# A change to a kernel

A Trainium2 kernel in Tile. Each change is traced through the code before it is run; then its result is given, and at the end why.

## The reference

~~~python
import numpy as np
import jax
import jax.numpy as jnp
def _softmax(x, axis=-1):
    return jax.nn.softmax(x, axis=axis)
def _gelu(x):
    return jax.nn.gelu(x, approximate=True)
def _silu(x):
    return jax.nn.silu(x)
def _sigmoid(x):
    return jax.nn.sigmoid(x)
def _layernorm(x, axis=-1, eps=1e-05):
    m = jnp.mean(x, axis=axis, keepdims=True)
    v = jnp.var(x, axis=axis, keepdims=True)
    return (x - m) / jnp.sqrt(v + eps)
def _scatter_add(tgt, idx, src, axis=0):
    return tgt.at[idx].add(src)
def _segment_sum(src, seg, n):
    return jax.ops.segment_sum(src, seg, n)
kernel_name = 'mk_gnn_resnorm_d1_gnn_r16_c835c6'
def setup_inputs(seed: int=0):
    np.random.seed(seed)
    _w = jnp.asarray
    def _rec_inputs():
        import jax
        import jax.numpy as jnp
        _gk = jax.random.key(seed)
        x = -0.0006008 + 1.001 * jax.random.normal(jax.random.fold_in(_gk, 1), (6250, 256), jnp.float32)
        src = jax.random.randint(jax.random.fold_in(_gk, 2), (100000,), 0, 6250, jnp.int32)
        dst = jnp.minimum((6250 * jax.random.uniform(jax.random.fold_in(_gk, 3), (100000,)) ** 2.0).astype(jnp.int32), 99999)
        _o = jnp.argsort(dst, stable=True)
        src = src[_o]
        dst = dst[_o]
        edge_attr_32 = 0.000398968 + 1.00027 * jax.random.normal(jax.random.fold_in(_gk, 11), (100000, 32), jnp.float32)
        edge_type_3 = jax.random.randint(jax.random.fold_in(_gk, 13), (100000,), 0, 3, jnp.int32)
        return (x, src, dst, edge_attr_32, edge_type_3)
    x, src, dst, edge_attr_32, edge_type_3 = _rec_inputs()
    def _L0_gnn_setup():
        import jax, jax.numpy as jnp
        import numpy as np
        N_NODES = 625
        N_EDGES = 10000
        D = 256
        NUM_REL = 3
        NUM_DISTS = 32
        N_LAYERS = 3
        def _gcn_forward(x, edge_index, edge_type, edge_attr, weights, roots, biases, edge_w, edge_b):
            n = x.shape[0]
            src, dst = (edge_index[0], edge_index[1])
            ew = edge_attr @ edge_w + edge_b
            rel_masks = [(edge_type == i).astype(x.dtype) for i in range(NUM_REL)]
            inv_cnt = [1.0 / jnp.maximum(jax.ops.segment_sum(m, dst, num_segments=n), 1.0) for m in rel_masks]
            for l in range(N_LAYERS):
                residual = x
                msg = jax.nn.relu(x[src] * ew)
                out = jnp.zeros((n, D), dtype=x.dtype)
                for i in range(NUM_REL):
                    h = jax.ops.segment_sum(msg * rel_masks[i][:, None], dst, num_segments=n)
                    h = h * inv_cnt[i][:, None]
                    out = out + h @ weights[l, i]
                out = out + x @ roots[l] + biases[l]
                x = residual + jax.nn.relu(out)
            return x
        key = jax.random.key(seed)
        ks = jax.random.split(key, 12)
        s = 1.0 / np.sqrt(D)
        inp = {'x': jax.random.normal(ks[0], (N_NODES, D), dtype=jnp.float32), 'edge_index': jax.random.randint(ks[1], (2, N_EDGES), 0, N_NODES, dtype=jnp.int32), 'edge_type': jax.random.randint(ks[2], (N_EDGES,), 0, NUM_REL, dtype=jnp.int32), 'edge_attr': jax.random.normal(ks[3], (N_EDGES, NUM_DISTS), dtype=jnp.float32), 'weights': jax.random.normal(ks[4], (N_LAYERS, NUM_REL, D, D), dtype=jnp.float32) * s, 'roots': jax.random.normal(ks[5], (N_LAYERS, D, D), dtype=jnp.float32) * s, 'biases': jax.random.normal(ks[6], (N_LAYERS, D), dtype=jnp.float32) * 0.01, 'edge_w': jax.random.normal(ks[7], (NUM_DISTS, D), dtype=jnp.float32) * (1.0 / np.sqrt(NUM_DISTS)), 'edge_b': jax.random.normal(ks[8], (D,), dtype=jnp.float32) * 0.01}
        return inp
    _L0_gnn_all = _L0_gnn_setup()
    _L0_gnn_in = {k: v for k, v in _L0_gnn_all.items() if k in ('weights', 'roots', 'biases', 'edge_w', 'edge_b')}
    del _L0_gnn_all
    return {'x': x, 'src': src, 'dst': dst, 'edge_attr_32': edge_attr_32, 'edge_type_3': edge_type_3, 'L0_gnn_weights': _L0_gnn_in['weights'], 'L0_gnn_roots': _L0_gnn_in['roots'], 'L0_gnn_biases': _L0_gnn_in['biases'], 'L0_gnn_edge_w': _L0_gnn_in['edge_w'], 'L0_gnn_edge_b': _L0_gnn_in['edge_b']}
def reference(x, src, dst, edge_attr_32, edge_type_3, L0_gnn_weights, L0_gnn_roots, L0_gnn_biases, L0_gnn_edge_w, L0_gnn_edge_b):
    import jax
    import jax.numpy as jnp
    def _L0_gnn_ref(x, edge_index, edge_type, edge_attr, weights, roots, biases, edge_w, edge_b):
        import jax, jax.numpy as jnp
        import numpy as np
        N_NODES = 625
        N_EDGES = 10000
        D = 256
        NUM_REL = 3
        NUM_DISTS = 32
        N_LAYERS = 3
        def _gcn_forward(x, edge_index, edge_type, edge_attr, weights, roots, biases, edge_w, edge_b):
            n = x.shape[0]
            src, dst = (edge_index[0], edge_index[1])
            ew = edge_attr @ edge_w + edge_b
            rel_masks = [(edge_type == i).astype(x.dtype) for i in range(NUM_REL)]
            inv_cnt = [1.0 / jnp.maximum(jax.ops.segment_sum(m, dst, num_segments=n), 1.0) for m in rel_masks]
            for l in range(N_LAYERS):
                residual = x
                msg = jax.nn.relu(x[src] * ew)
                out = jnp.zeros((n, D), dtype=x.dtype)
                for i in range(NUM_REL):
                    h = jax.ops.segment_sum(msg * rel_masks[i][:, None], dst, num_segments=n)
                    h = h * inv_cnt[i][:, None]
                    out = out + h @ weights[l, i]
                out = out + x @ roots[l] + biases[l]
                x = residual + jax.nn.relu(out)
            return x
        return _gcn_forward(x, edge_index, edge_type, edge_attr, weights, roots, biases, edge_w, edge_b)
    edge_index = jnp.stack([src, dst])
    x = _layernorm(x + _L0_gnn_ref(x, edge_index, edge_type_3, edge_attr_32, L0_gnn_weights, L0_gnn_roots, L0_gnn_biases, L0_gnn_edge_w, L0_gnn_edge_b), axis=-1)
    return x
_drawn_inputs = setup_inputs
def setup_inputs(seed=0):
    import zlib
    import numpy as np
    out = dict(_drawn_inputs(seed))
    spreads = {}
    factors = {'L0_gnn_biases': 8.0, 'L0_gnn_edge_b': 8.0}
    for name, (base, spread) in spreads.items():
        noise = np.random.default_rng([zlib.crc32(name.encode()), seed]).standard_normal(out[name].shape)
        drawn = base * np.exp(spread * noise) if base else spread * noise
        out[name] = jnp.asarray(drawn.astype(out[name].dtype))
    for name, factor in factors.items():
        out[name] = (out[name] * factor).astype(out[name].dtype)
    return out
~~~

## The kernel

This version passes the check below.

~~~python
from contextlib import ExitStack
import concourse.bass as bass
import concourse.tile as tile
from concourse import mybir
from concourse.masks import make_identity
from concourse._compat import with_exitstack
F32 = mybir.dt.float32
BF = mybir.dt.bfloat16
I32 = mybir.dt.int32
AF = mybir.ActivationFunctionType
ALU = mybir.AluOpType
AX = mybir.AxisListType
PSUM = bass.MemoryType.PSUM
DRAM = bass.MemoryType.DRAM
EPS = 1e-5
def split_edges(n_edges):
    for p in range(128, 0, -1):
        if n_edges % p == 0:
            return p, n_edges // p
@with_exitstack
def kernel_body(
    ctx: ExitStack,
    tc: tile.TileContext,
    x: bass.AP,
    src: bass.AP,
    dst: bass.AP,
    edge_attr: bass.AP,
    edge_type: bass.AP,
    weights: bass.AP,
    roots: bass.AP,
    biases: bass.AP,
    edge_w: bass.AP,
    edge_b: bass.AP,
    out: bass.AP,
):
    nc = tc.nc
    P = 128
    N, D = x.shape
    E, A = edge_attr.shape
    L, R = weights.shape[:2]
    NT = (N + P - 1) // P
    NP = NT * P
    K = R * NP
    HI = K // P
    NLAST = N - (NT - 1) * P
    EP, ET = split_edges(E)
    S = P - 1
    T = 4 * ((E // S + 1 + 3) // 4)
    ROWS = T * S + 1
    A1 = A + 1
    W = A + 3
    PAD = float(K + 1)
    DC = D // P
    NB = (R + 1) * DC
    const = ctx.enter_context(tc.tile_pool(name="const", bufs=1))
    dram = ctx.enter_context(tc.tile_pool(name="dram", bufs=1, space=DRAM))
    table = dram.tile([ROWS, W], F32, name="table")
    attr_t = dram.tile([A1, T * P], F32, name="attr_t")
    sums = dram.tile([K, D], F32, name="sums")
    x_mid = [dram.tile([N, D], F32, name=f"x_mid{l}") for l in range(L - 1)]
    def unordered(ins, group, reason):
        tc.declare_no_dep(ins.ins, group=group, reason=reason)
        tc.add_to_no_dep_group(group, ins.ins)
    def after_all(ins, earlier):
        for e in earlier:
            tc.add_manual_dep(ins.ins, e.ins.name, mybir.DependencyInfo(
                mybir.DependencyClass.Sync, mybir.DependencyReason.DATA))
    ident = const.tile([P, P], F32, name="ident")
    make_identity(nc, ident)
    ident_b = const.tile([P, P], BF, name="ident_b")
    nc.vector.tensor_copy(ident_b, ident)
    iota_f = const.tile([P, P], F32, name="iota_f")
    nc.gpsimd.iota(iota_f, pattern=[[1, P]], base=0, channel_multiplier=0,
                   allow_small_or_imprecise_dtypes=True)
    rel = const.tile([P, P], F32, name="rel")
    nc.gpsimd.iota(rel, pattern=[[1, P]], base=0, channel_multiplier=-1,
                   allow_small_or_imprecise_dtypes=True)
    row_f = const.tile([P, 1], F32, name="row_f")
    nc.gpsimd.iota(row_f, pattern=[[1, 1]], base=0, channel_multiplier=1,
                   allow_small_or_imprecise_dtypes=True)
    before = const.tile([P, P], F32, name="before")
    nc.vector.tensor_scalar(before, rel, 0.0, None, op0=ALU.is_gt)
    after = const.tile([P, P], F32, name="after")
    nc.vector.tensor_scalar(after, rel, 0.0, None, op0=ALU.is_lt)
    shift = const.tile([P, P], F32, name="shift")
    nc.vector.tensor_scalar(shift, rel, 1.0, None, op0=ALU.is_equal)
    ones = const.tile([P, P], F32, name="ones")
    nc.vector.memset(ones, 1.0)
    b_sb = const.tile([1, L, D], F32, name="b_sb")
    nc.scalar.dma_start(b_sb, biases[None, :, :])
    ew_sb = const.tile([A1, D], F32, name="ew_sb")
    nc.scalar.dma_start(ew_sb[:A, :], edge_w)
    nc.scalar.dma_start(ew_sb[A:A1, :], edge_b[None, :])
    x0 = const.tile([P, NT, D], F32, name="x0")
    nc.vector.memset(x0[:, NT - 1, :], 0.0)
    if NT > 1:
        nc.scalar.dma_start(x0[:, :NT - 1, :],
                            x[:(NT - 1) * P, :].rearrange("(c p) d -> p c d", p=P))
    nc.scalar.dma_start(x0[:NLAST, NT - 1, :], x[(NT - 1) * P:, :])
    inv = const.tile([P, HI], F32, name="inv")
    src_i = const.tile([P, T], I32, name="src_i")
    seg = const.tile([P, T], F32, name="seg")
    row_i = const.tile([P, T], I32, name="row_i")
    GA = 8
    with tc.tile_pool(name="keys", bufs=1) as keys, tc.tile_pool(name="hot", bufs=3) as hot, \
            tc.tile_pool(name="hist", bufs=1, space=PSUM) as hist_p:
        zero = keys.tile([P, 2048], F32, name="zero")
        nc.gpsimd.memset(zero, 0.0)
        zeroed = []
        flat = sums.rearrange("(p a) d -> p (a d)", p=P)
        width = K * D // P
        for c0 in range(0, width, 2048):
            c1 = min(width, c0 + 2048)
            zeroed.append(nc.sync.dma_start(flat[:, c0:c1], zero[:, :c1 - c0]))
        pad = keys.tile([P, W], F32, name="pad")
        nc.vector.memset(pad, 0.0)
        nc.vector.memset(pad[:, A1:A1 + 1], PAD)
        nc.sync.dma_start(table[0:1, :], pad[:1, :])
        for r0 in range(E + 1, ROWS, P):
            r1 = min(ROWS, r0 + P)
            nc.sync.dma_start(table[r0:r1, :], pad[:r1 - r0, :])
        dst_i = keys.tile([EP, ET], I32, name="dst_i")
        nc.sync.dma_start(dst_i, dst.rearrange("(p t) -> p t", p=EP))
        typ_i = keys.tile([EP, ET], I32, name="typ_i")
        nc.sync.dma_start(typ_i, edge_type.rearrange("(p t) -> p t", p=EP))
        src_e = keys.tile([EP, ET], I32, name="src_e")
        nc.sync.dma_start(src_e, src.rearrange("(p t) -> p t", p=EP))
        lo_i = keys.tile([EP, ET], I32, name="lo_i")
        nc.vector.tensor_scalar(lo_i, dst_i, P - 1, None, op0=ALU.bitwise_and)
        hi_i = keys.tile([EP, ET], I32, name="hi_i")
        nc.vector.tensor_scalar(hi_i, dst_i, 7, None, op0=ALU.arith_shift_right)
        lo = keys.tile([EP, ET], BF, name="lo")
        nc.vector.tensor_copy(lo, lo_i)
        hi = keys.tile([EP, ET], BF, name="hi")
        nc.vector.scalar_tensor_tensor(hi, typ_i, float(NT), hi_i, op0=ALU.mult, op1=ALU.add)
        meta = keys.tile([EP, ET, 3], F32, name="meta")
        nc.vector.memset(meta[:, :, 0], 1.0)
        key = keys.tile([EP, ET], F32, name="key")
        nc.vector.scalar_tensor_tensor(key, typ_i, float(NP), dst_i, op0=ALU.mult, op1=ALU.add)
        nc.vector.tensor_scalar(meta[:, :, 1], key, 1.0, None, op0=ALU.add)
        nc.vector.tensor_copy(meta[:, :, 2], src_e)
        iota_b = keys.tile([P, HI if HI > P else P], BF, name="iota_b")
        nc.gpsimd.iota(iota_b, pattern=[[1, iota_b.shape[1]]], base=0, channel_multiplier=0,
                       allow_small_or_imprecise_dtypes=True)
        before_b = keys.tile([P, P], BF, name="before_b")
        nc.vector.tensor_copy(before_b, before)
        def one_hots(t0, g):
            oh_lo = hot.tile([EP, GA, P], BF, name="oh_lo")
            nc.vector.tensor_tensor(oh_lo[:, :g], iota_b[:EP, None, :P].to_broadcast([EP, g, P]),
                                    lo[:, t0:t0 + g, None].to_broadcast([EP, g, P]), op=ALU.is_equal)
            oh_hi = hot.tile([EP, GA, HI], BF, name="oh_hi")
            nc.vector.tensor_tensor(oh_hi[:, :g], iota_b[:EP, None, :HI].to_broadcast([EP, g, HI]),
                                    hi[:, t0:t0 + g, None].to_broadcast([EP, g, HI]), op=ALU.is_equal)
            return oh_lo, oh_hi
        count_p = hist_p.tile([P, HI], F32, name="count_p")
        for t0 in range(0, ET, GA):
            g = min(GA, ET - t0)
            oh_lo, oh_hi = one_hots(t0, g)
            for i in range(g):
                nc.tensor.matmul(count_p, oh_lo[:, i, :], oh_hi[:, i, :],
                                 start=(t0 + i == 0), stop=(t0 + i == ET - 1))
        count = keys.tile([P, HI], F32, name="count")
        nc.vector.tensor_copy(count, count_p)
        least1 = keys.tile([P, HI], F32, name="least1")
        nc.vector.tensor_scalar(least1, count, 1.0, None, op0=ALU.max)
        nc.vector.reciprocal(inv, least1)
        run_a = keys.tile([P, HI], F32, name="run_a")
        run_b = keys.tile([P, HI], F32, name="run_b")
        nc.vector.memset(run_a[:, 0:1], 0.0)
        nc.vector.tensor_copy(run_a[:, 1:], count[:, :HI - 1])
        cur, nxt, step = run_a, run_b, 1
        while step < HI:
            nc.vector.tensor_copy(nxt[:, :step], cur[:, :step])
            nc.vector.tensor_add(nxt[:, step:], cur[:, step:], cur[:, :HI - step])
            cur, nxt, step = nxt, cur, 2 * step
        first_p = hist_p.tile([P, HI], F32, name="first_p")
        nc.tensor.matmul(first_p, before, count, start=True, stop=False)
        nc.tensor.matmul(first_p, ones, cur, start=False, stop=True)
        first = keys.tile([P, HI], F32, name="first")
        nc.vector.tensor_copy(first, first_p)
        used_p = hist_p.tile([P, HI], F32, name="used_p")
        nc.tensor.matmul(used_p, ident, first, start=True, stop=False, skip_group_check=True)
        place = keys.tile([EP, ET], F32, name="place")
        puts = []
        place_i = keys.tile([EP, ET], I32, name="place_i")
        with tc.tile_pool(name="rank", bufs=3) as rank, \
                tc.tile_pool(name="rank_p", bufs=2, space=PSUM) as rank_p:
            for t0 in range(0, ET, GA):
                g = min(GA, ET - t0)
                rec = rank.tile([EP, GA, W], F32, name="rec", bufs=4)
                nc.sync.dma_start(rec[:, :g, :A],
                                  edge_attr.rearrange("(p t) a -> p t a", p=EP)[:, t0:t0 + g, :])
                nc.scalar.activation(rec[:, :g, A:], meta[:, t0:t0 + g, :], AF.Copy)
                oh_lo, oh_hi = one_hots(t0, g)
                for h0 in range(0, g, 4):
                    h = min(4, g - h0)
                    row_p = rank_p.tile([P, 4, P], F32, name="row_p")
                    for i in range(h):
                        c = t0 + h0 + i
                        nc.tensor.matmul(row_p[:, i, :EP], lo[:, c:c + 1].to_broadcast([EP, P]),
                                         ident_b[:EP, :EP], start=True, stop=True)
                    lo_t = rank.tile([P, 4, P], F32, name="lo_t")
                    nc.vector.tensor_scalar(lo_t[:, :h, :EP], row_p[:, :h, :EP], row_f, None,
                                            op0=ALU.is_equal)
                    same = rank.tile([EP, 4, P], BF, name="same")
                    nc.vector.tensor_tensor(
                        same[:, :h, :EP], row_p[:EP, :h, :EP],
                        lo[:, t0 + h0:t0 + h0 + h, None].to_broadcast([EP, h, EP]), op=ALU.is_equal)
                    nc.vector.tensor_mul(same[:, :h, :EP], same[:, :h, :EP],
                                         before_b[:EP, None, :EP].to_broadcast([EP, h, EP]))
                    for i0 in range(0, h, 2):
                        n = min(2, h - i0)
                        at_p = rank_p.tile([EP, 2, HI], F32, name="at_p")
                        for i in range(i0, i0 + n):
                            used = rank.tile([P, HI], F32, name="used", bufs=4)
                            nc.scalar.activation(used, used_p, AF.Copy)
                            j = h0 + i
                            nc.tensor.matmul(used_p, oh_lo[:, j, :], oh_hi[:, j, :], start=False,
                                             stop=(t0 + j == ET - 1), skip_group_check=True)
                            nc.tensor.matmul(at_p[:, i - i0, :], lo_t[:, i, :EP], used,
                                             start=True, stop=False)
                            nc.tensor.matmul(at_p[:, i - i0, :], same[:, i, :EP], oh_hi[:, j, :],
                                             start=False, stop=True)
                        mine = rank.tile([EP, 2, HI], F32, name="mine")
                        j = h0 + i0
                        nc.vector.tensor_mul(mine[:, :n], at_p[:, :n], oh_hi[:, j:j + n, :])
                        nc.vector.tensor_reduce(place[:, t0 + j:t0 + j + n], mine[:, :n], AX.X, ALU.add)
                nc.vector.tensor_scalar(place_i[:, t0:t0 + g], place[:, t0:t0 + g], 1.0, None, op0=ALU.add)
                for i in range(g):
                    put = nc.gpsimd.indirect_dma_start(
                        out=table[:, :],
                        out_offset=bass.IndirectOffsetOnAxis(ap=place_i[:, t0 + i:t0 + i + 1], axis=0),
                        in_=rec[:, i, :], in_offset=None)
                    unordered(put, "table", "each edge has a row of its own")
                    puts.append(put)
    with tc.tile_pool(name="prep1", bufs=1) as prep1, tc.tile_pool(name="prep", bufs=3) as prep, \
            tc.tile_pool(name="prep_p", bufs=2, space=PSUM) as prep_p:
        key1 = prep1.tile([P, T], F32, name="key1")
        for t0 in range(0, T, GA):
            g = min(GA, T - t0)
            rec = prep.tile([P, GA, W], F32, name="rec_s")
            got = nc.sync.dma_start(rec[:, :g, :], bass.AP(
                tensor=table.tensor, offset=table.offset + t0 * S * W, ap=[[W, P], [S * W, g], [1, W]]))
            after_all(got, puts)
            nc.vector.tensor_copy(key1[:, t0:t0 + g], rec[:, :g, A1])
            nc.vector.tensor_copy(src_i[:, t0:t0 + g], rec[:, :g, A1 + 1])
            turned = prep.tile([A1, GA, P], F32, name="turned")
            for h0 in range(0, g, 4):
                h = min(4, g - h0)
                turn_p = prep_p.tile([A1, 4, P], F32, name="turn_p")
                for i in range(h):
                    nc.tensor.transpose(turn_p[:, i, :], rec[:, h0 + i, :A1], ident)
                nc.scalar.activation(turned[:, h0:h0 + h, :], turn_p[:, :h, :], AF.Copy)
            nc.scalar.dma_start(attr_t[:, t0 * P:(t0 + g) * P],
                                turned[:, :g, :].rearrange("a g p -> a (g p)"))
        begins = prep1.tile([P, T, 2], F32, name="begins")
        for c0 in range(0, T, 512):
            c1 = min(T, c0 + 512)
            prev_p = prep_p.tile([P, 512], F32, name="prev_p")
            nc.tensor.matmul(prev_p[:, :c1 - c0], shift, key1[:, c0:c1], start=True, stop=True)
            nc.vector.tensor_tensor(begins[:, c0:c1, 0], key1[:, c0:c1], prev_p[:, :c1 - c0],
                                    op=ALU.not_equal)
            seg_p = prep_p.tile([P, 512], F32, name="prev_p")
            nc.tensor.matmul(seg_p[:, :c1 - c0], after, begins[:, c0:c1, 0], start=True, stop=True)
            nc.vector.tensor_copy(seg[:, c0:c1], seg_p[:, :c1 - c0])
        nc.vector.tensor_mul(begins[:, :, 1], begins[:, :, 0], key1)
        nowhere = prep1.tile([P, 1], F32, name="nowhere")
        nc.vector.tensor_scalar(nowhere, row_f, PAD, None, op0=ALU.add)
        minus = prep1.tile([P, 1], F32, name="minus")
        nc.vector.tensor_scalar(minus, nowhere, 1.0, -1.0, op0=ALU.add, op1=ALU.mult)
        done = prep1.tile([P, 1], F32, name="done")
        nc.vector.tensor_scalar(done, row_f, 0.0, None, op0=ALU.is_gt)
        for c0 in range(0, T, 200):
            c1 = min(T, c0 + 200)
            to_p = prep_p.tile([P, 200, 2], F32, name="to_p")
            for t0 in range(c0, c1, 4):
                h = min(4, c1 - t0)
                oh = prep.tile([P, 4, P], F32, name="oh_seg")
                nc.vector.tensor_tensor(oh[:, :h], iota_f[:, None, :].to_broadcast([P, h, P]),
                                        seg[:, t0:t0 + h, None].to_broadcast([P, h, P]), op=ALU.is_equal)
                for i in range(h):
                    nc.tensor.matmul(to_p[:, t0 + i - c0, :], oh[:, i, :], begins[:, t0 + i, :],
                                     start=True, stop=True)
            to = prep.tile([P, 200, 2], F32, name="to")
            nc.vector.tensor_copy(to[:, :c1 - c0], to_p[:, :c1 - c0])
            row_s = prep.tile([P, 200], F32, name="row_s")
            nc.vector.scalar_tensor_tensor(row_s[:, :c1 - c0], to[:, :c1 - c0, 0], minus,
                                           to[:, :c1 - c0, 1], op0=ALU.mult, op1=ALU.add)
            nc.vector.tensor_scalar(row_i[:, c0:c1], row_s[:, :c1 - c0], done, nowhere,
                                    op0=ALU.mult, op1=ALU.add)
    state = ctx.enter_context(tc.tile_pool(name="state", bufs=1))
    x_sb = state.tile([P, NT, D], F32, name="x_sb")
    edge = ctx.enter_context(tc.tile_pool(name="edge", bufs=3))
    wpool = ctx.enter_context(tc.tile_pool(name="wpool", bufs=2))
    node = ctx.enter_context(tc.tile_pool(name="node", bufs=2))
    eps = const.tile([P, 1], F32, name="eps")
    nc.vector.memset(eps, EPS)
    def edge_phase(l, x_rows, readers):
        with tc.tile_pool(name=f"edge_p{l}", bufs=3, space=PSUM) as edge_p:
            last, puts = None, []
            for t0 in range(0, T, 2):
                if t0 % GA == 0:
                    g = min(GA, T - t0)
                    at = edge.tile([A1, GA, P], F32, name="at")
                    nc.sync.dma_start(at[:, :g, :].rearrange("a g p -> a (g p)"),
                                      attr_t[:, t0 * P:(t0 + g) * P])
                xs = edge.tile([P, 2, D], F32, name="xs", bufs=6)
                ew_p = edge_p.tile([P, 2, D], F32, name="ew_p")
                for i in range(2):
                    t = t0 + i
                    nc.gpsimd.indirect_dma_start(
                        out=xs[:, i, :], out_offset=None, in_=x_rows[:, :],
                        in_offset=bass.IndirectOffsetOnAxis(ap=src_i[:, t:t + 1], axis=0))
                    nc.tensor.matmul(ew_p[:, i, :], at[:, t % GA, :], ew_sb, start=True, stop=True)
                oh = edge.tile([P, 2, P], F32, name="oh")
                nc.vector.tensor_tensor(oh, iota_f[:, None, :].to_broadcast([P, 2, P]),
                                        seg[:, t0:t0 + 2, None].to_broadcast([P, 2, P]), op=ALU.is_equal)
                prod = edge.tile([P, 2, D], F32, name="prod")
                nc.vector.tensor_mul(prod, ew_p, xs)
                msg = edge.tile([P, 2, D], F32, name="msg")
                nc.scalar.activation(msg, prod, AF.Relu)
                sum_p = edge_p.tile([P, 2, D], F32, name="sum_p")
                for i in range(2):
                    if last is None:
                        nc.vector.memset(msg[0:1, 0, :], 0.0)
                    else:
                        nc.vector.tensor_copy(msg[0:1, i, :], last)
                    nc.tensor.matmul(sum_p[:, i, :], oh[:, i, :], msg[:, i, :], start=True, stop=True)
                    last = sum_p[0:1, i, :]
                res = edge.tile([P, 2, D], F32, name="res", bufs=4)
                nc.scalar.activation(res, sum_p, AF.Copy)
                for i in range(2):
                    put = nc.gpsimd.indirect_dma_start(
                        out=sums[:, :],
                        out_offset=bass.IndirectOffsetOnAxis(ap=row_i[:, t0 + i:t0 + i + 1], axis=0),
                        in_=res[:, i, :], in_offset=None, bounds_check=K - 1, oob_is_err=False)
                    unordered(put, f"sums{l}", "each segment has a row of its own")
                    after_all(put, readers)
                    puts.append(put)
        return puts
    def load_weights(l):
        w_sb = wpool.tile([P, NB, D], F32, name="w_sb")
        nc.scalar.dma_start(w_sb[:, :R * DC, :], weights[l].rearrange("r (c p) e -> p (r c) e", p=P))
        nc.scalar.dma_start(w_sb[:, R * DC:, :], roots[l].rearrange("(c p) e -> p c e", p=P))
        return w_sb
    def node_phase(l, w_sb, x_in, x_out, puts):
        loads = []
        rows = sums.rearrange("(r c p) d -> c p r d", r=R, p=P)
        with tc.tile_pool(name=f"node_p{l}", bufs=2, space=PSUM) as node_p:
            for c in range(NT):
                n = P if c < NT - 1 else NLAST
                h = node.tile([P, R, D], F32, name="h", bufs=3)
                loads.append(nc.sync.dma_start(h, rows[c]))
                after_all(loads[-1], puts)
                hs = node.tile([P, R, D], F32, name="hs")
                nc.vector.tensor_mul(hs, h, inv[:, c::NT, None].to_broadcast([P, R, D]))
                t_p = node_p.tile([P, NB, P], F32, name="t_p")
                for k in range(NB):
                    r, d = divmod(k, DC)
                    block = hs[:, r, d * P:(d + 1) * P] if r < R else x_in[:, c, d * P:(d + 1) * P]
                    nc.tensor.transpose(t_p[:, k, :], block, ident)
                t_s = node.tile([P, NB, P], F32, name="t_s")
                nc.scalar.activation(t_s[:, :NB // 2], t_p[:, :NB // 2], AF.Copy)
                nc.vector.tensor_copy(t_s[:, NB // 2:], t_p[:, NB // 2:])
                o_p = node_p.tile([P, D], F32, name="o_p")
                for k in range(NB):
                    nc.tensor.matmul(o_p, t_s[:, k, :], w_sb[:, k, :], start=(k == 0), stop=False)
                nc.tensor.matmul(o_p, ones[0:1, :], b_sb[:, l, :], start=False, stop=True)
                nc.vector.scalar_tensor_tensor(x_sb[:, c, :], o_p, 0.0, x_in[:, c, :],
                                               op0=ALU.max, op1=ALU.add)
                if x_out is not None:
                    nc.scalar.dma_start(x_out[c * P:c * P + n, :], x_sb[:n, c, :])
                    continue
                y = node.tile([P, D], F32, name="y")
                nc.vector.tensor_add(y, x_sb[:, c, :], x0[:, c, :])
                stats = node.tile([P, nc.vector.BN_STATS_DIM], F32, name="stats")
                nc.vector.bn_stats(stats, y)
                mv = node.tile([P, nc.vector.BN_AGGR_DIM], F32, name="mv")
                nc.vector.bn_aggr(mv, stats)
                std = node.tile([P, 1], F32, name="std")
                nc.scalar.activation(std, mv[:, 1:2], AF.Sqrt, bias=eps)
                rstd = node.tile([P, 1], F32, name="rstd")
                nc.vector.reciprocal(rstd, std)
                o_s = node.tile([P, D], F32, name="o_s", bufs=3)
                nc.vector.tensor_scalar(o_s, y, mv[:, 0:1], rstd, op0=ALU.subtract, op1=ALU.mult)
                nc.sync.dma_start(out[c * P:c * P + n, :], o_s[:n, :])
        return loads
    readers = zeroed
    for l in range(L):
        w_sb = load_weights(l)
        puts = edge_phase(l, x if l == 0 else x_mid[l - 1], readers)
        readers = node_phase(l, w_sb, x0 if l == 0 else x_sb, x_mid[l] if l < L - 1 else None, puts)
_INS = ['x', 'src', 'dst', 'edge_attr_32', 'edge_type_3', 'L0_gnn_weights', 'L0_gnn_roots',
        'L0_gnn_biases', 'L0_gnn_edge_w', 'L0_gnn_edge_b']
def kernel(**inputs):
    import numpy as _np
    import concourse.bacc as _bacc
    import concourse.tile as _tile
    from concourse import mybir as _mybir
    from concourse.bass_utils import run_bass_kernel_spmd as _run
    nc = _bacc.Bacc("TRN2", target_bir_lowering=False, num_devices=1)
    arrays, args = {}, []
    for name in _INS:
        a = _np.ascontiguousarray(inputs[name])
        arrays[f"in_{name}_dram"] = a
        args.append(nc.dram_tensor(f"in_{name}_dram", a.shape, _mybir.dt.from_np(a.dtype),
                                   kind="ExternalInput").ap())
    shape = tuple(inputs["x"].shape)
    args.append(nc.dram_tensor("out_0_dram", shape, _mybir.dt.float32, kind="ExternalOutput").ap())
    with _tile.TileContext(nc) as tc:
        kernel_body(tc, *args)
    r = _run(nc, [arrays], core_ids=[0])
    return r.results[0]["out_0_dram"]
~~~

## The check

Each version is built for the chip and then run in the instruction-level simulator with its race detector on. The run must end, and the outputs must be finite and agree with the reference within bounds. A version can fail by a data race, a semaphore race, a deadlock, NaN or inf, wrong values, a read of memory that it has not written, or a refusal by the build. The simulator fills memory that was never written with NaN and refuses most reads of bytes that still belong to an earlier tile. Tile gives a tile its slot at its first write; tiles of one tag take their slots in the order in which the code first writes them, while other ready work may be reordered; a deadlock over slots is found when the kernel is built. The race detector takes semaphore waits and drains, with what follows from them, as order. Queue order serves between TensorE's matmuls and transposes, except in the row-tile case below; on another engine it does not order a compute instruction's write after an earlier compute instruction's read, whatever the distance. It also counts as data races, when nothing orders them, two engines on one PSUM bank and 32-partition quadrant, reads included; two matmuls from different row tiles of one tiling mode into one bank and quadrant; and two Pool instructions in which different Q7 cores both read or both write the same 16 partitions, the cores being counted from each operand's start partition. A wait on an engine's compute instruction covers its earlier compute instructions. Most reads of SBUF or PSUM bytes last written under another tensor's name are refused, padding included.

## Change 1, to the kernel above

~~~diff
--- before.py
+++ after.py
@@ -18,7 +18,7 @@
         if n_edges % p == 0:
             return p, n_edges // p
 @with_exitstack
-def kernel_body(
+def general_path(
     ctx: ExitStack,
     tc: tile.TileContext,
     x: bass.AP,
@@ -291,7 +291,7 @@
     state = ctx.enter_context(tc.tile_pool(name="state", bufs=1))
     x_sb = state.tile([P, NT, D], F32, name="x_sb")
     edge = ctx.enter_context(tc.tile_pool(name="edge", bufs=3))
-    wpool = ctx.enter_context(tc.tile_pool(name="wpool", bufs=2))
+    wpool = ctx.enter_context(tc.tile_pool(name="wpool", bufs=1))
     node = ctx.enter_context(tc.tile_pool(name="node", bufs=2))
     eps = const.tile([P, 1], F32, name="eps")
     nc.vector.memset(eps, EPS)
@@ -301,7 +301,7 @@
             for t0 in range(0, T, 2):
                 if t0 % GA == 0:
                     g = min(GA, T - t0)
-                    at = edge.tile([A1, GA, P], F32, name="at")
+                    at = edge.tile([A1, GA, P], F32, name="at", bufs=2)
                     nc.sync.dma_start(at[:, :g, :].rearrange("a g p -> a (g p)"),
                                       attr_t[:, t0 * P:(t0 + g) * P])
                 xs = edge.tile([P, 2, D], F32, name="xs", bufs=6)
@@ -390,6 +390,388 @@
         w_sb = load_weights(l)
         puts = edge_phase(l, x if l == 0 else x_mid[l - 1], readers)
         readers = node_phase(l, w_sb, x0 if l == 0 else x_sb, x_mid[l] if l < L - 1 else None, puts)
+@with_exitstack
+def ordered_path(ctx, tc, x, edge_attr, weights, roots, biases, edge_w, edge_b, out, src_i, seg, place_i, consts):
+    nc = tc.nc
+    P = 128
+    N, D = x.shape
+    E, A = edge_attr.shape
+    L, R = weights.shape[:2]
+    NT = (N + P - 1) // P
+    T = (E + P - 1) // P
+    T -= T % -2
+    U = T // 2
+    A1 = A + 1
+    DC = D // P
+    UP = P // 2
+    AR = UP + A1
+    WK = R * WIN
+    AHEAD = 6
+    starts, _, _ = schedule(N, E)
+    ident, ones, iota_w = consts
+    dram = ctx.enter_context(tc.tile_pool(name="dram_o", bufs=1, space=DRAM))
+    ew_all = dram.tile([(U + 1) // 2, P, 4 * D], F32, name="ew_all")
+    x_mid = [dram.tile([N, D], F32, name=f"x_mid{l}") for l in range(L - 1)]
+    big = ctx.enter_context(tc.tile_pool(name="big", bufs=1))
+    ew_sb = big.tile([P, D], F32, name="ew_sb")
+    for row in (0, UP):
+        nc.scalar.dma_start(ew_sb[row:row + A, :], edge_w)
+        nc.scalar.dma_start(ew_sb[row + A:row + A1, :], edge_b[None, :])
+    x_all = big.tile([P, NT, D], F32, name="x_all")
+    nc.vector.memset(x_all[:, NT - 1, :], 0.0)
+    last = N - (NT - 1) * P
+    for c0 in range(0, NT - 1, 6):
+        n = min(6, NT - 1 - c0)
+        nc.scalar.dma_start(x_all[:, c0:c0 + n, :], x[c0 * P:(c0 + n) * P, :].rearrange("(c p) d -> p c d", p=P))
+    nc.scalar.dma_start(x_all[:last, NT - 1, :], x[N - last:, :])
+    x_root = big.tile([P, NT, D], F32, name="x_root")
+    acc = big.tile([P, DC + 1, R, RING + WIN], F32, name="acc")
+    nc.vector.memset(acc, 0.0)
+    inv = big.tile([P, NT, R], F32, name="inv")
+    zero = big.tile([P, 1], F32, name="zero_o")
+    nc.vector.memset(zero, 0.0)
+    eps = big.tile([P, 1], F32, name="eps")
+    nc.vector.memset(eps, EPS)
+    full_ones = big.tile([P, P], F32, name="full_ones")
+    nc.vector.memset(full_ones, 1.0)
+    ans = [big.tile([P, 2, 2, UP], F32, name=f"an{i}") for i in range(2)]
+    for an in ans:
+        nc.vector.memset(an, 0.0)
+        nc.vector.memset(an[:, :, :, A:A1], 1.0)
+    edge = ctx.enter_context(tc.tile_pool(name="edge", bufs=2))
+    wpool = ctx.enter_context(tc.tile_pool(name="wpool", bufs=1))
+    ew_pool = ctx.enter_context(tc.tile_pool(name="ew_p", bufs=1, space=PSUM))
+    h_pool = ctx.enter_context(tc.tile_pool(name="h_p", bufs=2, space=PSUM))
+    o_pool = ctx.enter_context(tc.tile_pool(name="o_p", bufs=1, space=PSUM))
+    r_pool = ctx.enter_context(tc.tile_pool(name="r_p", bufs=1, space=PSUM))
+    t_pool = ctx.enter_context(tc.tile_pool(name="turn_p", bufs=1, space=PSUM))
+    def load_attrs(q):
+        an = ans[q % 2]
+        t0 = 4 * q
+        full = min(4, E // P - t0)
+        if full > 0:
+            nc.sync.dma_start(an.rearrange("p k i a -> p (k i) a")[:, :full, :A],
+                              edge_attr[t0 * P:(t0 + full) * P, :].rearrange("(g p) a -> p g a", p=P))
+        if 0 <= full < 4 and (t0 + full) * P < E:
+            nc.sync.dma_start(an.rearrange("p k i a -> p (k i) a")[:E - (t0 + full) * P, full, :A],
+                              edge_attr[(t0 + full) * P:, :])
+    def layer(l):
+        x_rows = x if l == 0 else x_mid[l - 1]
+        r_sb = wpool.tile([P, DC, D], F32, name="r_sb")
+        nc.scalar.dma_start(r_sb, roots[l].rearrange("(c p) e -> p c e", p=P))
+        b_sb = wpool.tile([P, D], F32, name="b_sb")
+        nc.scalar.dma_start(b_sb, biases[l:l + 1, :].to_broadcast([P, D]))
+        w_sb = wpool.tile([P, R * DC, D], F32, name="w_sb")
+        CH = DC + 1 if l == 0 else DC
+        xs, ews, ew_ps, ats, ohs, h_ps, turns, o_ps, rs = {}, {}, {}, {}, {}, {}, {}, {}, {}
+        x0s, mvs, places = {}, {}, []
+        def gather(u):
+            xs[u] = edge.tile([P, 2, D], F32, name="xs", bufs=8)
+            for i in range(2):
+                t = 2 * u + i
+                nc.gpsimd.indirect_dma_start(
+                    out=xs[u][:, i, :], out_offset=None, in_=x_rows[:, :],
+                    in_offset=bass.IndirectOffsetOnAxis(ap=src_i[:, t:t + 1], axis=0))
+        def load_ew(q):
+            ews[q] = edge.tile([P, 2, 2, D], F32, name="ew_s", bufs=4)
+            if l > 0:
+                n = min(2, U - 2 * q)
+                nc.sync.dma_start(ews[q][:, :n].rearrange("p k i d -> p (k i d)"), ew_all[q, :, :n * 2 * D])
+        def store_ew(q):
+            n = min(2, U - 2 * q)
+            nc.sync.dma_start(ew_all[q, :, :n * 2 * D], ews[q][:, :n].rearrange("p k i d -> p (k i d)"))
+        def turn(u):
+            if u % 2 == 0:
+                turns[u // 2] = t_pool.tile([P, 2, P], F32, name="turn_p")
+            nc.tensor.transpose(turns[u // 2][:, u % 2, :], ans[u // 2 % 2][:, u % 2].rearrange("p i a -> p (i a)"),
+                                ident)
+        def keep_attrs(u):
+            ats[u] = edge.tile([AR, P], F32, name="at", bufs=3)
+            nc.scalar.activation(ats[u], turns[u // 2][:AR, u % 2, :], AF.Copy)
+        def make_ew(u):
+            if u % 2 == 0:
+                ew_ps[u // 2] = ew_pool.tile([P, 2, 2, D], F32, name="ew_p")
+            for i in range(2):
+                nc.tensor.matmul(ew_ps[u // 2][:, i, u % 2, :], ats[u][i * UP:i * UP + A1, :],
+                                 ew_sb[i * UP:i * UP + A1, :], start=True, stop=True)
+        def keep_ew(u):
+            nc.scalar.activation(ews[u // 2][:, u % 2], ew_ps[u // 2][:, :, u % 2, :], AF.Copy)
+        def weigh(u):
+            ew = ew_ps[u // 2][:, :, u % 2, :] if l == 0 else ews[u // 2][:, u % 2]
+            nc.vector.tensor_mul(xs[u], ew, xs[u])
+        def bound(u):
+            nc.scalar.activation(xs[u], xs[u], AF.Relu)
+        def one_hot(u):
+            ohs[u] = edge.tile([P, 2, WK], F32, name="oh", bufs=4)
+            nc.vector.tensor_tensor(ohs[u], iota_w[:, None, :].to_broadcast([P, 2, WK]),
+                                    seg[:, 2 * u:2 * u + 2, None].to_broadcast([P, 2, WK]), op=ALU.is_equal)
+        def reduce(u):
+            h_ps[u] = h_pool.tile([P, DC + 1, WK], F32, name="h_p")
+            for d in range(CH):
+                for i in range(2):
+                    nc.tensor.matmul(h_ps[u][:, d, :], xs[u][:, i, d * P:(d + 1) * P] if d < DC else full_ones,
+                                     ohs[u][:, i, :], start=(i == 0), stop=(i == 1))
+        def add(u):
+            if u % 8 == 0:
+                k = min(4, -(-(U - u) // 2))
+                _, packed = nc.values_load_multi_w_load_instructions(
+                    place_i[0:1, u // 2:u // 2 + k], engines=[mybir.EngineType.DVE], min_val=0, max_val=PACK * PACK - 1,
+                    skip_runtime_bounds_check_because="each half is below RING")
+                places.clear()
+                for v in packed:
+                    places.extend([v & (PACK - 1), v >> PACK.bit_length() - 1])
+            place = nc.s_assert_within(places[u % 8], 0, RING - 1,
+                                       skip_runtime_bounds_check_because="it is a place in the ring")
+            there = acc[:, :CH, :, bass.ds(place, WIN)]
+            nc.vector.tensor_tensor(there, h_ps[u][:, :CH].rearrange("p c (r w) -> p c r w", r=R), there, op=ALU.add)
+        def root_turn(c):
+            rs[c] = r_pool.tile([P, 2, DC * P], F32, name="r_p")
+            for d in range(DC):
+                nc.tensor.transpose(rs[c][:, 0, d * P:(d + 1) * P], x_all[:, c, d * P:(d + 1) * P], ident)
+            t_s = edge.tile([P, DC, P], F32, name="t_s")
+            nc.scalar.activation(t_s, rs[c][:, 0, :], AF.Copy)
+            return t_s
+        def root_mul(c, t_s):
+            for d in range(DC):
+                nc.tensor.matmul(rs[c][:, 1, :], t_s[:, d, :], r_sb[:, d, :], start=(d == 0), stop=(d == DC - 1))
+        def root_keep(c):
+            nc.vector.tensor_add(x_root[:, c, :], rs[c][:, 1, :], b_sb)
+            if l == L - 1:
+                nc.vector.tensor_add(x_all[:, c, :], x_all[:, c, :], x0s[c])
+        def node_mul(c, part):
+            n = min(P, N - c * P)
+            slot = c % (RING // P) * P
+            if part == 0:
+                o_ps[c] = o_pool.tile([P, 4, D], F32, name="o_p")
+            o_p = o_ps[c]
+            for r in ((0, 1), (2,))[part]:
+                for d in range(DC):
+                    nc.tensor.matmul(o_p[:n, r, :], acc[:, d, r, slot:slot + n], w_sb[:, r * DC + d, :],
+                                     start=(d == 0), stop=(d == DC - 1))
+            if l == 0 and part == 1:
+                for r in range(R):
+                    nc.tensor.matmul(o_p[:n, 3, r:r + 1], acc[0:1, DC, r, slot:slot + n], ones[0:1, 0:1],
+                                     start=True, stop=True)
+        def wrap(c):
+            nc.vector.tensor_add(acc[:, :CH, :, :WIN], acc[:, :CH, :, :WIN], acc[:, :CH, :, RING:])
+        def clear(c):
+            slot = c % (RING // P) * P
+            nc.scalar.activation(acc[:, :CH, :, slot:slot + P],
+                                 zero[:, :, None, None].to_broadcast([P, CH, R, P]), AF.Copy)
+            if slot == 0 and c > 0:
+                nc.scalar.activation(acc[:, :CH, :, RING:], zero[:, :, None, None].to_broadcast([P, CH, R, WIN]),
+                                     AF.Copy)
+        def node_end(c):
+            n = min(P, N - c * P)
+            o_p = o_ps[c]
+            if l == 0:
+                nc.vector.tensor_scalar(inv[:n, c, :], o_p[:n, 3, :R], 1.0, None, op0=ALU.max)
+                nc.vector.reciprocal(inv[:n, c, :], inv[:n, c, :])
+            for r in range(R):
+                nc.vector.scalar_tensor_tensor(x_root[:n, c, :], o_p[:n, r, :], inv[:n, c, r:r + 1], x_root[:n, c, :],
+                                               op0=ALU.mult, op1=ALU.add)
+            nc.vector.scalar_tensor_tensor(x_all[:n, c, :], x_root[:n, c, :], 0.0, x_all[:n, c, :],
+                                           op0=ALU.max, op1=ALU.add)
+            if l < L - 1:
+                nc.sync.dma_start(x_mid[l][c * P:c * P + n, :], x_all[:n, c, :])
+                return
+            stats = edge.tile([P, nc.vector.BN_STATS_DIM], F32, name="stats")
+            nc.vector.bn_stats(stats[:n], x_all[:n, c, :])
+            mv = mvs[c] = edge.tile([P, nc.vector.BN_AGGR_DIM + 1], F32, name="mv")
+            nc.vector.bn_aggr(mv[:n, :nc.vector.BN_AGGR_DIM], stats[:n])
+            nc.scalar.activation(mv[:n, 2:3], mv[:n, 1:2], AF.Sqrt, bias=eps[:n])
+        def norm(c):
+            n = min(P, N - c * P)
+            mv = mvs[c]
+            nc.vector.reciprocal(mv[:n, 1:2], mv[:n, 2:3])
+            nc.vector.tensor_scalar(x_all[:n, c, :], x_all[:n, c, :], mv[:n, 0:1], mv[:n, 1:2],
+                                    op0=ALU.subtract, op1=ALU.mult)
+            nc.sync.dma_start(out[c * P:c * P + n, :], x_all[:n, c, :])
+        def load_x0(c):
+            n = min(P, N - c * P)
+            x0s[c] = edge.tile([P, D], F32, name="x0")
+            if n < P:
+                nc.vector.memset(x0s[c], 0.0)
+            nc.sync.dma_start(x0s[c][:n, :], x[c * P:c * P + n, :])
+        root_at = {3 + (U - 40) * c // NT: c for c in range(NT)}
+        node_at = {s: c for c, s in enumerate(starts)}
+        t_ss = {}
+        for it in range(-8, starts[-1] + 4):
+            def has(k):
+                return 0 <= it + k < U
+            if has(AHEAD):
+                gather(it + AHEAD)
+            if l == 0 and has(8) and (it + 8) % 2 == 0:
+                load_attrs((it + 8) // 2)
+            if has(AHEAD) and (it + AHEAD) % 2 == 0:
+                load_ew((it + AHEAD) // 2)
+            if it == 10:
+                nc.sync.dma_start(w_sb, weights[l].rearrange("r (c p) e -> p (r c) e", p=P))
+            if l == L - 1 and it + 3 in root_at:
+                load_x0(root_at[it + 3])
+            if has(0):
+                reduce(it)
+            if has(1):
+                weigh(it + 1)
+            if has(-1):
+                add(it - 1)
+            if has(1):
+                bound(it + 1)
+            if l == 0:
+                if has(3):
+                    turn(it + 3)
+                if has(2):
+                    make_ew(it + 2)
+                if has(3):
+                    keep_attrs(it + 3)
+                if has(2):
+                    keep_ew(it + 2)
+                    if (it + 2) % 2 == 1 or it + 2 == U - 1:
+                        store_ew((it + 2) // 2)
+            if it in root_at:
+                t_ss[root_at[it]] = root_turn(root_at[it])
+            if it - 1 in root_at:
+                root_mul(root_at[it - 1], t_ss[root_at[it - 1]])
+            if it - 2 in root_at:
+                root_keep(root_at[it - 2])
+            if it + 1 in node_at and node_at[it + 1] % (RING // P) == 0 and node_at[it + 1] > 0:
+                wrap(node_at[it + 1])
+            if it in node_at:
+                node_mul(node_at[it], 0)
+            if it - 1 in node_at:
+                node_mul(node_at[it - 1], 1)
+            if it - 2 in node_at:
+                clear(node_at[it - 2])
+                node_end(node_at[it - 2])
+            if it - 3 in node_at and l == L - 1:
+                norm(node_at[it - 3])
+            if has(2):
+                one_hot(it + 2)
+    with tc.manual_schedule():
+        for l in range(L):
+            layer(l)
+WIN = 40
+RING = 1024
+PACK = 2048
+def schedule(N, E):
+    P = 128
+    U = -(-E // (2 * P))
+    NT = -(-N // P)
+    starts, done = [], []
+    for c in range(NT):
+        edges = E * min(1.0, (P * (c + 1) / N) ** 0.5)
+        done.append(U if c == NT - 1 else min(U, -(-int(edges) // (2 * P)) + 4))
+        starts.append(max(done[-1] + 1, starts[-1] + 3 if starts else 0))
+    least = [P * sum(d <= u for d in done) for u in range(U)]
+    most = [min(N, P * (sum(s + 2 <= u for s in starts) + RING // P)) - WIN for u in range(U)]
+    return starts, least, most
+@with_exitstack
+def kernel_body(ctx, tc, x, src, dst, edge_attr, edge_type, weights, roots, biases, edge_w,
+                            edge_b, out):
+    nc = tc.nc
+    P = 128
+    N, D = x.shape
+    E = src.shape[0]
+    NT = (N + P - 1) // P
+    J = 7
+    Q = -(-E // (P * J))
+    TC = Q * J
+    T = (E + P - 1) // P
+    T -= T % -2
+    U = T // 2
+    WK = 3 * WIN
+    keep = ctx.enter_context(tc.tile_pool(name="keep", bufs=1))
+    ident = keep.tile([P, P], F32, name="ident_o")
+    make_identity(nc, ident)
+    ones = keep.tile([1, P], F32, name="ones_o")
+    nc.vector.memset(ones, 1.0)
+    iota_w = keep.tile([P, WK], F32, name="iota_w")
+    nc.gpsimd.iota(iota_w, pattern=[[1, WK]], base=0, channel_multiplier=0,
+                   allow_small_or_imprecise_dtypes=True)
+    src_i = keep.tile([P, TC], I32, name="src_io")
+    seg = keep.tile([P, TC], F32, name="seg_o")
+    place_i = keep.tile([1, (U + 1) // 2], I32, name="place_i")
+    flag = keep.tile([1, 1], I32, name="flag")
+    with tc.tile_pool(name="look", bufs=1) as look, tc.tile_pool(name="look_p", bufs=2, space=PSUM) as look_p:
+        def by_tile(ap, pad, name):
+            full, rest = divmod(E, P * J)
+            raw = look.tile([Q, P * J], I32, name=name + "_raw")
+            if rest:
+                nc.vector.memset(raw, pad)
+                nc.sync.dma_start(raw[full:full + 1, :rest], ap[full * P * J:].rearrange("(o n) -> o n", o=1))
+            nc.sync.dma_start(raw[:full, :], ap[:full * P * J].rearrange("(q n) -> q n", q=full))
+            raw_f = look.tile([Q, J, P], F32, name=name + "_rf")
+            nc.vector.tensor_copy(raw_f.rearrange("q j p -> q (j p)"), raw)
+            turned = look.tile([P, Q, J], F32, name=name + "_t")
+            for j0 in range(0, J, 4):
+                h = min(4, J - j0)
+                turn = look_p.tile([P, 4, Q], F32, name="turn")
+                for j in range(h):
+                    nc.tensor.transpose(turn[:, j, :], raw_f[:, j0 + j, :], ident[:Q, :Q])
+                nc.scalar.activation(turned.rearrange("p q j -> p j q")[:, j0:j0 + h, :], turn[:, :h, :], AF.Copy)
+            return turned.rearrange("p q j -> p (q j)")
+        src_t = by_tile(src, 0, "src")
+        nc.vector.tensor_copy(src_i, src_t)
+        dst_t = by_tile(dst, 0, "dst")
+        typ_t = by_tile(edge_type, 1000, "typ")
+        base = look.tile([1, U], F32, name="base")
+        nc.vector.tensor_scalar(base, dst_t[0:1, 0:2 * U:2], float(N - WIN), 0.0, op0=ALU.min, op1=ALU.max)
+        base_i = look.tile([1, U + 1], I32, name="base_i")
+        nc.vector.memset(base_i, 0)
+        nc.vector.tensor_copy(base_i[:, :U], base)
+        ring_i = look.tile([1, U + 1], I32, name="ring_i")
+        nc.vector.tensor_scalar(ring_i, base_i, RING - 1, None, op0=ALU.bitwise_and)
+        ring = look.tile([1, U + 1], F32, name="ring")
+        nc.vector.tensor_copy(ring, ring_i)
+        place = look.tile([1, (U + 1) // 2], F32, name="place")
+        nc.vector.scalar_tensor_tensor(place, ring[:, 1::2], float(PACK), ring[:, 0:U:2], op0=ALU.mult, op1=ALU.add)
+        nc.vector.tensor_copy(place_i, place)
+        _, least_at, most_at = schedule(N, E)
+        limits = look.tile([1, 2, U], F32, name="limits")
+        for k, ats in enumerate((least_at, most_at)):
+            u0 = 0
+            for u in range(1, U + 1):
+                if u == U or ats[u] != ats[u0]:
+                    nc.gpsimd.memset(limits[:, k, u0:u], float(ats[u0]))
+                    u0 = u
+        nc.vector.tensor_sub(limits[:, 0, :], limits[:, 0, :], base)
+        nc.vector.tensor_sub(limits[:, 1, :], base, limits[:, 1, :])
+        astray = look.tile([1, 1], F32, name="astray")
+        nc.vector.tensor_reduce(astray, limits, AX.XY, ALU.max)
+        base_p = look_p.tile([P, 512], F32, name="base_p")
+        nc.tensor.matmul(base_p[:, :U], ones, base, start=True, stop=True)
+        off = look.tile([P, TC], F32, name="off")
+        nc.vector.tensor_tensor(off[:, :2 * U].rearrange("p (u i) -> p u i", i=2),
+                                dst_t[:, :2 * U].rearrange("p (u i) -> p u i", i=2),
+                                base_p[:, :U, None].to_broadcast([P, U, 2]), op=ALU.subtract)
+        nc.vector.scalar_tensor_tensor(seg[:, :2 * U], typ_t[:, :2 * U], float(WIN), off[:, :2 * U],
+                                       op0=ALU.mult, op1=ALU.add)
+        ends = look.tile([P, 4], F32, name="ends")
+        nc.vector.memset(ends, 0.0)
+        full, rest = divmod(E, P)
+        nc.vector.tensor_reduce(ends[:, 0:1], off[:, :full], AX.X, ALU.max)
+        nc.vector.tensor_reduce(ends[:, 1:2], off[:, :full], AX.X, ALU.min)
+        if rest:
+            nc.vector.tensor_copy(ends[:rest, 2:3], off[:rest, full:full + 1])
+        most = look.tile([P, 1], F32, name="most")
+        nc.vector.tensor_reduce(most, ends[:, 0:3], AX.X, ALU.max)
+        least = look.tile([P, 1], F32, name="least")
+        nc.vector.tensor_reduce(least, ends[:, 0:3], AX.X, ALU.min)
+        beyond = look.tile([P, 1], F32, name="beyond")
+        nc.vector.tensor_scalar(beyond, most, float(1 - WIN), None, op0=ALU.add)
+        nc.vector.scalar_tensor_tensor(beyond, least, -1.0, beyond, op0=ALU.mult, op1=ALU.max)
+        beyond_p = look_p.tile([1, P], F32, name="beyond_p", bufs=1)
+        nc.tensor.transpose(beyond_p, beyond, ident)
+        worst = look.tile([1, 1], F32, name="worst")
+        nc.vector.tensor_reduce(worst, beyond_p, AX.X, ALU.max)
+        nc.vector.tensor_tensor(worst, worst, astray, op=ALU.max)
+        nc.vector.tensor_scalar(flag, worst, 0.0, None, op0=ALU.is_gt)
+    unordered = nc.values_load(flag[0:1, 0:1], min_val=0, max_val=1)
+    with tc.If(unordered == 0) as order:
+        ordered_path(tc, x, edge_attr, weights, roots, biases, edge_w, edge_b, out, src_i, seg, place_i,
+                     (ident, ones, iota_w))
+    with order.Else():
+        general_path(tc, x, src, dst, edge_attr, edge_type, weights, roots, biases, edge_w, edge_b, out)
 _INS = ['x', 'src', 'dst', 'edge_attr_32', 'edge_type_3', 'L0_gnn_weights', 'L0_gnn_roots',
         'L0_gnn_biases', 'L0_gnn_edge_w', 'L0_gnn_edge_b']
 def kernel(**inputs):
~~~

### Trace

1. The hunks, in order.
 - `kernel_body` becomes `general_path`. Its `wpool` goes from 2 buffers to 1, and `at` goes from 3 to 2.
 - `ordered_path` is new. It holds `x_all`, `x_root`, the ring `acc`, two persistent attribute tiles `ans`, rotating tiles `xs`, `ew_s`, `at`, `oh`, PSUM pools `ew_p`, `h_p`, `o_p`, `r_p`, `turn_p`, and DRAM `ew_all`, `x_mid`.
 - `schedule` computes `starts` and the `least` and `most` limits.
 - The new `kernel_body` builds `src_i`, `seg`, `place_i` and `flag`, then branches with `tc.If`.

2. Shapes. N=6250, D=256, E=100000, A=32, L=R=3, so NT=49, T=782, U=391. J=7 gives Q=112 and TC=784. `full, rest` is 111, 544. `raw` is [112, 896], and the memset comes before the tail DMA, so the padding is written. Each `turn` tile takes 4*112*4=1792 bytes, inside one bank. `look_p` uses 2+2+1=5 banks.

3. Does the general path still fit beside `keep`?
 - `const`: 3872+3072+1024+50176+608+9504+32=68288.
 - `state`: 50176.
 - `edge`: 8192+12288+3072+6144+6144+8192=44032.
 - `wpool`: 8192.
 - `node`: 9216+6144+8192+2048+256+3072=28928.
 - `keep`: 512+512+480+3136+3136+800+32=8608.
 - The total is 208224 bytes. The usable space is about 208 KiB (the Trainium skill's SBUF page), so it fits. The smaller `wpool` and `at` pay for `keep`. With one weight slot, the load for layer l+1 waits for the matmuls of layer l, and those depend on nothing later, so no cycle arises.

4. Ordered path space. `big` is about 142912 bytes, `edge` about 42368, `wpool` 9216 and `keep` 8608, 203104 in all, which fits. PSUM: `ew_p` 2 banks, `h_p` 2, `o_p` 2, `r_p` 1, `turn_p` 1, exactly 8.

5. Which branch is taken? `flag` is set if an edge lies before its unit's `base` or 40 or more nodes past it, or if the limits are crossed. The destinations are sorted from 6250*u^2. Near the top there are about 8 edges per node, so 256 edges span about 32 nodes with a spread of about 2. Reaching 40 needs almost four deviations, in only a few dozen units. The `+ 4` units in `done` are 1024 edges against a count spread of at most about 158. The ordered branch is therefore almost certainly the one run.

6. Are row tiles mixed in one bank? `make_ew` uses K=33 at partitions 0 and 64, which are different row tiles. The outputs are `ew_ps[u // 2][:, i, u % 2, :]`, and each i covers 2*256*4=2048 bytes, its own bank. Bank i only ever receives row tile i. This closes.

7. Accumulation groups. In `reduce`, each d starts and stops before the next d, so clearing the bank's bits hurts no open group. In `node_mul(c, 1)` the r=2 group stops before the K=1 count matmuls start in the same bank. This closes.

8. Slot rotation in manual order.
 - `xs`, 8 buffers: `gather(it+6)` takes the slot of unit it-2, last read by `reduce` two trips earlier.
 - `oh`, 4 buffers: `one_hot(it+2)` follows `reduce(it-2)`.
 - `ew_p`, 1 buffer: `make_ew(it+2)` comes after `weigh(it+1)` of this trip and `keep_ew(it+1)` of the last.
 - `turn_p`: `turn(it+3)` follows `keep_attrs(it+2)`.
 - `o_p`: starts are at least 3 apart and `node_end` comes at +2.
 No slot cycle appears.

9. The ring. `place` is at most 1023, so the window ends at 1063, inside RING+WIN=1064. `wrap(8)` runs one trip before `node_mul(8,0)`, and `done` has by then moved `base` past that chunk. The clear follows the multiplications. `x_root` for c=0 is written at trip 5, while the first node start is trip 56+4+1=61; for c=48, 348 against 392. This closes.

10. The attribute tiles are not rotating pool tiles: `ans = [... for i in range(2)]`, each allocated once. The writer is `load_attrs(q)` into `ans[q % 2]`. The reader is `turn(u)` from `ans[u // 2 % 2]`. Is each load read before the next one lands on the same tile?
 - Writer trip: `has(8) and (it + 8) % 2 == 0`, so q is loaded at it = 2q-8: q=0 at -8, q=1 at -6, q=2 at -4, q=3 at -2.
 - Reader trip: `has(3)` gives `turn(u)` at it = u-3: unit 0 at -3, unit 1 at -2, unit 2 at -1, unit 3 at 0.
 - `load_attrs(2)` at trip -4 writes `ans[0]`, and `turn(0)` at trip -3 comes after it. Units 0 and 1, which need q=0, find tiles 8 to 11 instead of tiles 0 to 3.

11. Same question in the middle and within a trip. `load_attrs(q)` stands above `turn` in the body. At it=100, q=54 goes into `ans[0]`, while `turn(103)` needs q=51 in `ans[1]`. That tile received q=53 at it=98. At it=101, `turn(104)` needs q=52 in `ans[0]`, which holds q=54 since it=100. Every unit thus reads attributes two groups, 1024 edges, later than its own. At the end the last load is q=195 at it=382, and `turn(386)` at it=383 needs q=193 but finds q=195 in `ans[1]`. Only q=194 and q=195 have no later overwrite.

12. Could the tool order repair this? Dependencies follow program order: the second load waits on the first as a write after a write, and `turn(0)` waits on the latest writer. The reads are ordered and the memory is written, so there is no race and no NaN. The data is simply another group's. `manual_schedule` keeps that written order.

13. Size of the error. The wrong `ats` feed `make_ew`. `weigh` uses the result in layer 0, and `store_ew` puts the same values in `ew_all` for layers 1 and 2. The attributes are independent unit normals, so `ew` for nearly every edge is uncorrelated with the right one. Messages, node sums and the normalised output all change by order one.

14. Remaining places. `ew_sb` rows 33 to 63 are never written, but the matmuls read only 0..32 and 64..96. `ans` is zeroed and its column A set to 1 before loading. Padded edges carry type 1000, so their `seg` matches no column of `iota_w`. Reuse of `w_sb` at `it == 10` follows the previous layer's node multiplications.

15. Weighing. The space sums, banks and rotating tiles close. The one fault is certain whenever the ordered branch runs: the attribute load runs up to four units ahead with only two buffers, and replaces data not yet transposed. The forecast is finite but wrong output. The residual doubt is the rare fallback to the general path, or a builder refusal that the printed lines do not show.

Verdict before the run: it gives wrong values (chance of passing: 4 in 100).

### Result

The version gave wrong values.

~~~text
output 0 (6250, 256): relative error 5.398e-01 (under 2e-2 is asked for); farthest at (2959, 107): 1.4200372695922852 for 5.444879055023193
~~~

## Trying a fix

Steps 10 and 11 found this fault: `ans` has 2 tiles, and the load 8 units ahead replaces data before `turn` reads it. That fits relative error 5.398e-01 on output 0, 1.42 for 5.44 at (2959, 107). A repair must place each load after the last transpose of group q-2 and before the first of q.

~~~diff
--- before.py
+++ after.py
@@ -602,6 +602,6 @@
             if has(AHEAD):
                 gather(it + AHEAD)
-            if l == 0 and has(8) and (it + 8) % 2 == 0:
-                load_attrs((it + 8) // 2)
+            if l == 0 and has(5) and (it + 5) % 2 == 0:
+                load_attrs((it + 5) // 2)
             if has(AHEAD) and (it + AHEAD) % 2 == 0:
                 load_ew((it + AHEAD) // 2)
~~~

Group q is now loaded at trip 2q-5. The tile's previous group is last transposed at trip 2q-6, and q is first transposed at 2q-3, so every unit reads its own attributes. Loads q=0 to 195 all still occur, from trip -5 to trip 385. No space or bank count changes, and the write waits for the earlier transposes as before. The remaining risk is another value fault, such as in the ring or the root schedule, hidden by the large error. Chance of passing: 93 in 100.

The patched version passed the check.

The pass confirms that the changed load trip cures the fault; the patched version was not run on a chip. "A repair must place each load after the last transpose of group q-2" holds only while `ans` has two tiles: four would allow the old lead, for 2048 more bytes a partition, not run here. The patch gives up lead, two trips instead of five from load to first transpose. It changes two lines, and no other place needs mending.

## Why change 1 failed

The rule comes from the code: a persistent tile chosen by index gets its dependencies in written order, so a later load that is written first simply replaces the data. Before the change, edge attributes went through pool tiles such as `rec_s` and `at`, where each group is a new tile whose slot waits for the readers of the old one. A chip executing the failing order would compute with the same wrong attributes, so it would be harmed too.

The trace in hindsight. The forecast was right; step 10 decided it, with the real cause.

Step 11: "Every unit thus reads attributes two groups" and "needs q=193 but finds q=195 in `ans[1]`". `load_attrs(195)` has `full` 1 and then 32 rows, so it replaces only tile 772's place and 32 rows of tile 773's. Unit 387 keeps its own attributes, as do units 388 to 390.

Step 9: "for c=48, 348 against 392". `starts[47]` is already 392 and starts are at least 3 apart, so `starts[48]` is 395; the order still holds.

Step 15: "up to four units ahead". Group q is loaded at 2q-8 and first read at 2q-3, five trips later.

The patched version differs only in `ordered_path` and passes, which settles what step 5 left likely rather than shown, that the ordered branch was the one run. That the failing version ran at all settles the doubt in step 15 about a builder refusal.

To carry over. When a software pipeline picks persistent tiles by `index % n`, write down the trip of each load and of its last reader, with their order inside a trip, and check that load q+n comes after the last reader of q and before the first reader of q+n.
